# Recommender tower: kernel-weighted pairwise embedding interactions and a three-layer MLP

A Trainium2 kernel in raw Bass, and a series of changes to it. Each change is traced through the code, then its result is given.

For each tile of 128 samples GpSimd gathers 32 embedding fields, Scalar and GpSimd split them into a float32r high part and a low remainder, and the Tensor engine transposes them in quads through `psE`. Over 33 slots the Tensor engine multiplies the quads by the split kernel `kst` into three PSUM slots of `T`, the Vector engine multiplies by the partner embeddings into `prod`, and the products are reduced into `z` by Vector and Scalar or by matmuls into `psZ` followed by a Vector fold. In the first tile the kernel arrives in 33 chunks through the five-slot ring `raw`, which lies in the buffer `mlp` that later holds the MLP weights and activations. The MLP of earlier tiles runs in nine batches that share `psE` (as `psM`) with the transposes, in a software pipeline of two tiles per body. Every order between engines is an explicit semaphore count.

## The inputs

The reference program's inputs, by name, type and shape:

~~~text
dense_ctx: float32 [2048, 16]
ids: int32 [2048, 32]
tbl_0: float32 [1000, 64]
tbl_1: float32 [125000, 64]
tbl_2: float32 [12500, 64]
tbl_3: float32 [1250, 64]
tbl_4: float32 [12500, 64]
tbl_5: float32 [125000, 64]
tbl_6: float32 [1000, 64]
tbl_7: float32 [12500, 64]
tbl_8: float32 [125000, 64]
tbl_9: float32 [1000, 64]
tbl_10: float32 [1000, 64]
tbl_11: float32 [1250, 64]
tbl_12: float32 [12500, 64]
tbl_13: float32 [12500, 64]
tbl_14: float32 [1250, 64]
tbl_15: float32 [1000, 64]
tbl_16: float32 [1250, 64]
tbl_17: float32 [12500, 64]
tbl_18: float32 [1250, 64]
tbl_19: float32 [12500, 64]
tbl_20: float32 [1000, 64]
tbl_21: float32 [1000, 64]
tbl_22: float32 [1000, 64]
tbl_23: float32 [12500, 64]
tbl_24: float32 [1250, 64]
tbl_25: float32 [1250, 64]
tbl_26: float32 [1250, 64]
tbl_27: float32 [1000, 64]
tbl_28: float32 [1250, 64]
tbl_29: float32 [1000, 64]
tbl_30: float32 [1000, 64]
tbl_31: float32 [1000, 64]
W_top1: float32 [512, 512]
b_top1: float32 [512]
W_top2: float32 [512, 256]
b_top2: float32 [256]
W_top3: float32 [256, 1]
L0_rec_kernel: float32 [64, 496, 64]
~~~

## The kernel

This version passes the check below.

~~~python
from contextlib import ExitStack
import concourse.bass as bass
from concourse import mybir
ALU = mybir.AluOpType
ACT = mybir.ActivationFunctionType
AX_X = mybir.AxisListType.X
F32 = mybir.dt.float32
F32R = mybir.dt.float32r
I32 = mybir.dt.int32
U32 = mybir.dt.uint32
P = 128
BANK = 512
QF = 4
SLOT = 16
QUAD_LEADS = (1, 1, 1, 1, 1, 1, 1, 1)
MLP_LEADS = (1, 1, 1, 1, 1, 1, 1, 1, 1)
LOW_AFTER = (1, 2, 3, 5)
WITHIN_AT = {7: 0, 18: 2, 26: 4, 31: 6, 32: 6}
T_RING = 3
SHARED_RING = 3
SUMMED_RING = 2
ACT_PAIRS = 8
K_LEAD, K_STEP = 10, 2
K_AHEAD = 3
MLP_SLOTS = ((0, 5), (0, 10), (0, 16), (0, 22), (0, 29), (1, 5), (1, 10), (1, 16), (1, 22))
GATHER_FROM, GATHER_STEP = 0.5, 0.85
FOLD = 8
KRING = 5
def plan(fields):
    quads = fields // QF
    kinds = [(i, j) for i in range(quads) for j in range(i + 1, quads)]
    for s, i in WITHIN_AT.items():
        kinds.insert(s, (i, None))
    slots, n = [], 0
    for i, j in kinds:
        if j is None:
            quad = [QF * i, QF * i + QF]
            crossing = [(q + a, q + b) for q in quad for a in (0, 1) for b in (2, 3)]
            beside = [(q + a, q + a + 1) for q in quad for a in (0, 2)]
            last = [s for s, x in WITHIN_AT.items() if x == i]
            pairs = crossing + beside if len(last) == 1 else crossing if len(slots) == last[0] else beside
        else:
            pairs = [(QF * i + a, QF * j + b) for a in range(QF) for b in range(QF)]
        slots.append((n, pairs, i, j))
        n += len(pairs)
    assert n == fields * (fields - 1) // 2 and len(slots) % T_RING == 0
    return slots
def runs(pairs):
    out = []
    for m, (i, _) in enumerate(pairs):
        if out and out[-1][0] == i:
            out[-1][2] += 1
        else:
            out.append([i, m, 1])
    return out
def dlrm_tower(nc, dense, ids, tables, W1, b1, W2, b2, W3, KT, out):
    B, DC = dense.shape
    NF = len(tables)
    D = tables[0].shape[1]
    H1, H2 = W2.shape
    TILES = B // P
    BODIES = TILES // 2
    NP = NF * (NF - 1) // 2
    QUADS = NF // QF
    KC = W1.shape[0] // P
    M1, M2 = H1 // P, H2 // P
    PB = 2 * P
    SLOTS = plan(NF)
    NS = len(SLOTS)
    assert NP + DC == KC * P and M1 == KC and D == P // 2 and TILES % 2 == 0
    uses = [[s for s, (_, pairs, _, _) in enumerate(SLOTS) if any(i // QF == q for i, _ in pairs)] for q in range(QUADS)]
    first_use, last_use = [min(x) for x in uses], [max(x) for x in uses]
    ERING = 4
    TR_AT = {1: (0, 2), 3: (0, 3), 8: (0, 4), 14: (0, 5), 20: (0, 6), 24: (0, 7), 27: (1, 0), 31: (1, 1)}
    CAST_AT = {3: (0, 4), 8: (0, 5), 14: (0, 6), 18: (0, 7), 21: (1, 0), 24: (1, 1), 28: (1, 2), 31: (1, 3)}
    START_CAST_AT = {0: 2, 2: 3}
    for s, (ahead, q) in TR_AT.items():
        before = q + QUADS * ahead - ERING
        assert before < 0 or s >= last_use[before]
        assert s < first_use[q] + NS * ahead
    GATHERS_AT = {}
    for q in range(QUADS):
        at = min(s for s, (_, _, i, j) in enumerate(SLOTS) if q in ((i, i + 1) if j is None else (j,)))
        GATHERS_AT.setdefault(at, []).append(q)
    WHOLE = [4, 12, 20]
    HALVED = [0, 8, 16, 24, 28, 30]
    SUMMED = sorted(WHOLE + HALVED)
    SHARED = [s for s in range(NS) if s not in SUMMED]
    assert all(len(SLOTS[s][1]) == SLOT for s in SUMMED)
    assert 2 * len(SUMMED) % SUMMED_RING == 0 and 2 * len(SHARED) % SHARED_RING == 0
    STEPS = D // FOLD
    def place(u, s):
        if s in SHARED:
            return (len(SHARED) * u + SHARED.index(s)) % SHARED_RING
        return SHARED_RING + (len(SUMMED) * u + SUMMED.index(s)) % SUMMED_RING
    def by_slot(items):
        at = {}
        for s, *item in items:
            at.setdefault(s % NS, []).append((s // NS, *item))
        return at
    SUM_AT = by_slot([(k + 3, k) for k in SUMMED])
    FOLD_AT = by_slot([(k + 4, k) for k in SUMMED])
    REDUCE_AT = by_slot([(k + 1 + (k + 1 in SUMMED), k) for k in SHARED])
    PAST = 1 + max(s for at in (SUM_AT, FOLD_AT, REDUCE_AT) for s in at if any(x[0] for x in at[s]))
    MLP = [("z", 1)] + [("layer1", m) for m in range(M1)] + [("layer2", m) for m in range(M2)] + [("layer3", 0), ("z", 0)]
    BATCHES = len(MLP)
    MLP_AT = {at: batch for batch, at in enumerate(MLP_SLOTS)}
    assert len(MLP_AT) == BATCHES and not any(s in TR_AT or s in SUM_AT for _, s in MLP_AT)
    QUAD_EVAC_AT = {(s - lead) % NS: (x[0] - (s < lead), x[1]) for (s, x), lead in zip(TR_AT.items(), QUAD_LEADS)}
    MLP_EVAC_AT = {(u, s - lead): batch for ((u, s), batch), lead in zip(MLP_AT.items(), MLP_LEADS)}
    def quads_before(s):
        return sum(x <= s for x in TR_AT)
    def batches_before(u, s):
        return sum(at < (u, s) for at in MLP_AT)
    ctx = ExitStack()
    with ctx:
        def sb(name, shape, dt):
            return ctx.enter_context(nc.sbuf_tensor(name, shape, dt))
        def sem(name):
            return ctx.enter_context(nc.semaphore(name))
        kst = sb("kst", [P, NP * D], F32R)
        E = sb("E", [P, 2, NF, D], F32)
        nat = sb("nat", [P, 2, QF, 2, D], F32R)
        eA = sb("eA", [P, ERING, QF, P], F32R)
        eB = sb("eB", [P, ERING, QF, P], F32R)
        prod = sb("prod", [P, SHARED_RING + SUMMED_RING, SLOT * D], F32)
        z = sb("z", [P, 2, KC * P], F32)
        mlp = sb("mlp", [P, (KC + M1 + M2) * PB + KC * H1 + M1 * H2], F32)
        mlp_at = 0
        def part(blocks, width):
            nonlocal mlp_at
            mlp_at += blocks * width
            return mlp[:, mlp_at - blocks * width:mlp_at].rearrange("p (k c) -> p k c", k=blocks)
        zT, h1T, h2T, w1, w2 = part(KC, PB), part(M1, PB), part(M2, PB), part(KC, H1), part(M1, H2)
        raw = [mlp[0:D, r * SLOT * D:(r + 1) * SLOT * D] for r in range(KRING)]
        w3 = sb("w3", [P, M2], F32)
        b1c = sb("b1c", [P, M1], F32)
        b2c = sb("b2c", [P, M2], F32)
        identr = sb("identr", [P, P], F32R)
        ident = identr[:, :].bitcast(F32)
        ident_start = z[:, 0, 0:P]
        idx = sb("idx", [P, 2, NF], I32)
        y = sb("y", [1, PB], F32)
        T = ctx.enter_context(nc.psum_tensor("T", [P, T_RING, SLOT * D], F32))
        psE = psM = ctx.enter_context(nc.psum_tensor("psE", [P, BANK], F32))
        psZ = ctx.enter_context(nc.psum_tensor("psZ", [P, SLOT, FOLD], F32))
        idx_in = [sem(f"idx_in{u}") for u in range(2)]
        gathered = [[sem(f"gathered{u}_{q}") for q in range(QUADS)] for u in range(2)]
        dense_in = [sem(f"dense_in{u}") for u in range(2)]
        weights_in = sem("weights_in")
        k_in = [sem(f"k_in{r}") for r in range(KRING)]
        kh_done = sem("kh_done")
        k_done = sem("k_done")
        ident_0 = sem("ident_0")
        ident_1 = sem("ident_1")
        identr_done = sem("identr_done")
        cast_done = sem("cast_done")
        low_done = sem("low_done")
        e_transposed = sem("e_transposed")
        a_done = sem("a_done")
        b_done = [sem(f"b_done{r}") for r in range(ERING)]
        t_ready = sem("t_ready")
        mult_done = sem("mult_done")
        dve_reduced = sem("dve_reduced")
        act_reduced = sem("act_reduced")
        summed = sem("summed")
        folded = sem("folded")
        halved = sem("halved")
        mlp_pe = sem("mlp_pe")
        mlp_act = sem("mlp_act")
        y_out = sem("y_out")
        def share(size):
            return size - ACT_PAIRS * size // SLOT
        def k_cols(s):
            return slice(SLOTS[s][0] * D, (SLOTS[s][0] + len(SLOTS[s][1])) * D)
        def k_before(s, lead):
            upto = [min(NS, lead + K_STEP * x) for x in (s - 1, s)]
            return range(upto[0] if s else 0, upto[1])
        def bodies(eng, body):
            body(0, True, False)
            with eng.Fori(1, BODIES - 1) as b:
                body(b, False, False)
            body(BODIES - 1, False, True)
        def ordinal(b, batch):
            return (b - 1) * BATCHES + 1 + batch
        END = ordinal(BODIES, 0)
        def free_bank(i):
            return T[:, i // 2, i % 2 * BANK:(i % 2 + 1) * BANK]
        def z_read(b, u):
            return ordinal(b, BATCHES - 1) + 1 if u == 0 else ordinal(b + 1, 0) + 1
        block = ctx.enter_context(nc.Block())
        @block.sync
        def _(sp):
            def load_k(c):
                if c >= KRING:
                    sp.wait_ge(k_done, c - KRING + 1)
                sp.dma_start(raw[c % KRING][:, 0:len(SLOTS[c][1]) * D], KT[:, k_cols(c)]).then_inc(k_in[c % KRING], 16)
            def load_idx(t, u):
                sp.dma_start(idx[:, u, :], ids[bass.ts(t, P), :]).then_inc(idx_in[u], 16)
            def load_dense(t, u):
                sp.dma_start(z[:, u, NP:NP + DC], dense[bass.ts(t, P), :]).then_inc(dense_in[u], 16)
            def swap_halves(Q, r):
                sp.wait_ge(a_done, Q + 1)
                sp.dma_start(eB[0:D, r].bitcast(F32), eA[D:P, r].bitcast(F32)).then_inc(b_done[r], 16)
                sp.dma_start(eB[D:P, r].bitcast(F32), eA[0:D, r].bitcast(F32)).then_inc(b_done[r], 16)
            def store_y(b, more=0):
                sp.wait_ge(mlp_act, ordinal(b, BATCHES - 2) + 1 + more)
                sp.dma_start(out[:, bass.ts(b - 1, PB)], y[:, :]).then_inc(y_out, 16)
            load_idx(0, 0)
            for c in range(KRING):
                load_k(c)
            load_idx(1, 1)
            for c in range(KRING, K_LEAD):
                load_k(c)
            swap_halves(0, 0)
            def body(b, first, last):
                for u in range(2):
                    t = 2 * b + u
                    for s in range(NS):
                        if first and u == 0:
                            for c in k_before(s, K_LEAD + KRING):
                                if c >= K_LEAD:
                                    load_k(c)
                            if s == 0:
                                swap_halves(1, 1)
                            if s == 2:
                                load_dense(0, 0)
                                load_dense(1, 1)
                            if s == 13:
                                sp.wait_ge(k_done, NS)
                                sp.dma_start(w1[:, :, :], W1.rearrange("(k p) m -> p k m", p=P)).then_inc(weights_in, 16)
                                sp.dma_start(w2[:, :, :], W2.rearrange("(k p) m -> p k m", p=P)).then_inc(weights_in, 16)
                                sp.dma_start(w3[:, :], W3).then_inc(weights_in, 16)
                                sp.dma_start(b1c[:, :], b1).then_inc(weights_in, 16)
                                sp.dma_start(b2c[:, :], b2).then_inc(weights_in, 16)
                        if s == (12, 30)[u] and not (first and u == 0) and not (last and u == 1):
                            sp.wait_ge(mlp_pe, z_read(b - 1 + u, 1 - u))
                            load_dense(t + 1, 1 - u)
                        if s == 26 and not last:
                            sp.wait_ge(mult_done, NS * t + max(GATHERS_AT) + 1)
                            load_idx(t + 2, u)
                        if s in TR_AT:
                            ahead, q = TR_AT[s]
                            if not (last and u == 1 and ahead):
                                swap_halves(QUADS * (t + ahead) + q, q % ERING)
                        if u == 1 and s == 26 and not first:
                            store_y(b)
            bodies(sp, body)
            store_y(BODIES, 1)
            sp.wait_ge(y_out, 16 * BODIES)
        @block.gpsimd
        def _(pool):
            def gather(u, start, end):
                for f in range(start, end):
                    nc.gpsimd.indirect_dma_start(
                        out=E[:, u, f, :], out_offset=None, in_=tables[f],
                        in_offset=bass.IndirectOffsetOnAxis(ap=idx[:, u, f:f + 1].bitcast(U32), axis=0),
                    ).then_inc(gathered[u][f // QF], 16)
            def low(Q, u, q):
                pool.wait_ge(cast_done, Q + 1)
                nc.gpsimd.tensor_tensor(nat[:, q % 2, :, 1, :], E[:, u, QF * q:QF * q + QF, :],
                                        nat[:, q % 2, :, 0, :].bitcast(F32), ALU.subtract).then_inc(low_done, 1)
            nc.gpsimd.memset(ident_start, 0.0).then_inc(ident_0, 1)
            pool.wait_ge(idx_in[0], 16)
            gather(0, 0, QF)
            pool.wait_ge(ident_0, 1)
            nc.gpsimd.affine_select(out=ident_start, in_=ident_start, compare_op=ALU.not_equal, fill=1.0,
                                    base=0, pattern=[[-1, P]], channel_multiplier=1).then_inc(ident_1, 1)
            for q in range(1, QUADS):
                gather(0, QF * q, QF * q + QF)
                if q in LOW_AFTER:
                    Q = LOW_AFTER.index(q)
                    low(Q, 0, Q)
            def halve(t, u, s):
                pool.wait_ge(mult_done, NS * t + s + 1)
                x = prod[:, place(u, s), :].rearrange("p (n h) -> p n h", h=D)
                nc.gpsimd.tensor_tensor(x[:, :, 0:D // 2], x[:, :, 0:D // 2], x[:, :, D // 2:D], ALU.add).then_inc(halved, 1)
            ORDER = [(k + 1, "halve", k) for k in HALVED] + [(0, "low", (0, 3))]
            ORDER += [(at + 1, "low", which) for at, which in CAST_AT.items() if at + 1 < 28]
            ORDER += [(GATHER_FROM + GATHER_STEP * f, "gather", f) for f in range(NF)]
            ORDER.sort(key=lambda x: x[0])
            def body(b, first, last):
                for u in range(2):
                    t = 2 * b + u
                    more = not (last and u == 1)
                    if not (first and u == 0):
                        low(QUADS * t + 2, u, 2)
                    if more:
                        pool.wait_ge(idx_in[1 - u], 16 * (b + 1 + u))
                        if not (first and u == 0):
                            pool.wait_ge(mult_done, NS * t)
                    for _, what, x in ORDER:
                        if what == "low" and (more or not x[0]) and not (first and u == 0 and x == (0, 3)):
                            low(QUADS * (t + x[0]) + x[1], u ^ x[0], x[1])
                        if what == "gather" and more:
                            gather(1 - u, x, x + 1)
                        if what == "halve" and not (first and u == 0):
                            halve(t, u, x)
            bodies(pool, body)
        @block.scalar
        def _(act):
            def cast_k(cs):
                for c in cs:
                    act.wait_ge(k_in[c % KRING], 16 * (c // KRING + 1))
                    nc.scalar.activation(kst[0:D, k_cols(c)], raw[c % KRING][:, 0:len(SLOTS[c][1]) * D],
                                         ACT.Copy).then_inc(kh_done, 1)
            def cast(Q, b, u, q, start=False):
                act.wait_ge(gathered[u][q], 16 * QF * (b + 1))
                if not start:
                    act.wait_ge(e_transposed, Q - 1)
                nc.scalar.activation(nat[:, q % 2, :, 0, :], E[:, u, QF * q:QF * q + QF, :],
                                     ACT.Copy).then_inc(cast_done, 1)
            def evacuate_quad(Q, q):
                act.wait_ge(e_transposed, Q + 1)
                fields = min(QF, NF - 1 - QF * q)
                nc.scalar.activation(eA[:, q % ERING, 0:fields, :],
                                     psE[:, 0:fields * P].rearrange("p (f b) -> p f b", b=P),
                                     ACT.Copy).then_inc(a_done, 1)
            def mlp_evacuate(b, batch):
                act.wait_ge(mlp_pe, ordinal(b, batch) + 1)
                what, m = MLP[batch]
                if what == "z":
                    last = nc.scalar.activation(zT[:, :, m * P:(m + 1) * P], psM[:, :].rearrange("p (k b) -> p k b", k=KC), ACT.Copy)
                elif what == "layer1":
                    last = nc.scalar.activation(h1T[:, m, :], psM[:, 0:PB], ACT.Relu, bias=b1c[:, m:m + 1])
                elif what == "layer2":
                    last = nc.scalar.activation(h2T[:, m, :], psM[:, 0:PB], ACT.Relu, bias=b2c[:, m:m + 1])
                else:
                    last = nc.scalar.activation(y[:, :], psM[0:1, 0:PB], ACT.Copy)
                last.then_inc(mlp_act, 1)
            def reduce(t, u, s):
                n, size = SLOTS[s][0], len(SLOTS[s][1])
                act.wait_ge(mult_done, NS * t + s + 1)
                for m in range(share(size), size):
                    x = prod[:, place(u, s), m * D:(m + 1) * D]
                    last = nc.scalar.activation(x, x, ACT.Copy, accum_out=z[:, u, n + m:n + m + 1])
                last.then_inc(act_reduced, 1)
            cast_k(range(0, 5))
            cast(0, 0, 0, 0, start=True)
            cast_k(range(5, 8))
            evacuate_quad(0, 0)
            cast_k(range(8, 9))
            cast(1, 0, 0, 1, start=True)
            def body(b, first, last):
                for u in range(2):
                    t = 2 * b + u
                    more = not (last and u == 1)
                    for s in range(NS):
                        if first and u == 0:
                            cast_k(c for c in k_before(s, K_LEAD + K_AHEAD) if c >= 9)
                            if s == 0:
                                evacuate_quad(1, 1)
                            if s in START_CAST_AT:
                                cast(START_CAST_AT[s], 0, 0, START_CAST_AT[s])
                        if s in QUAD_EVAC_AT:
                            ahead, q = QUAD_EVAC_AT[s]
                            if more or not ahead:
                                evacuate_quad(QUADS * (t + ahead) + q, q)
                        if s in CAST_AT:
                            ahead, q = CAST_AT[s]
                            if more or not ahead:
                                bb, uu = (b, u) if not ahead else (b, 1) if u == 0 else (b + 1, 0)
                                cast(QUADS * (t + ahead) + q, bb, uu, q)
                        batch = MLP_EVAC_AT.get((u, s))
                        if first and batch == BATCHES - 1:
                            act.wait_ge(weights_in, 5 * 16)
                        if batch is not None and (batch == BATCHES - 1 or not first):
                            mlp_evacuate(b, batch)
                        if u == 1 and s == 31 and not first:
                            act.wait_ge(y_out, 16 * b)
                        if s == 0 and not (first):
                            act.wait_ge(mlp_pe, z_read(b - 1, u))
                        if s in SHARED:
                            reduce(t, u, s)
            bodies(act, body)
            act.wait_ge(mlp_pe, END + 2)
            nc.scalar.activation(zT[:, :, P:PB], free_bank(0).rearrange("p (k b) -> p k b", k=KC), ACT.Copy).then_inc(mlp_act, 1)
            for m in range(M1):
                last = nc.scalar.activation(h1T[:, m, 0:P], psM[:, m * P:(m + 1) * P], ACT.Relu, bias=b1c[:, m:m + 1])
            last.then_inc(mlp_act, 1)
            for m in range(M1):
                act.wait_ge(mlp_pe, END + 3 + m)
                nc.scalar.activation(h1T[:, m, P:PB], free_bank(1 + m)[:, 0:P], ACT.Relu, bias=b1c[:, m:m + 1]).then_inc(mlp_act, 1)
            for m in range(M2):
                act.wait_ge(mlp_pe, END + 3 + M1 + m)
                nc.scalar.activation(h2T[:, m, :], free_bank((5 + m) % 6)[:, 0:PB], ACT.Relu, bias=b2c[:, m:m + 1]).then_inc(mlp_act, 1)
            act.wait_ge(mlp_pe, END + 3 + M1 + M2)
            nc.scalar.activation(y[:, :], free_bank(1)[0:1, 0:PB], ACT.Copy).then_inc(mlp_act, 1)
        @block.vector
        def _(dve):
            def low_k(c):
                dve.wait_ge(kh_done, c + 1)
                nc.vector.tensor_tensor(kst[D:P, k_cols(c)], raw[c % KRING][:, 0:len(SLOTS[c][1]) * D],
                                        kst[0:D, k_cols(c)].bitcast(F32), ALU.subtract).then_inc(k_done, 1)
            def multiply(b, t, u, s, first):
                _, pairs, i, j = SLOTS[s]
                for q in GATHERS_AT.get(s, []):
                    dve.wait_ge(gathered[u][q], 16 * QF * (b + 1))
                dve.wait_ge(t_ready, NS * t + s + 1)
                early = first and u == 0
                if s in SUMMED:
                    k = SUMMED.index(s)
                    if not (early and k < SUMMED_RING):
                        dve.wait_ge(summed, len(SUMMED) * t + k - SUMMED_RING + 1)
                else:
                    k = SHARED.index(s)
                    if not (early and k < SHARED_RING):
                        before = len(SHARED) * t + k - SHARED_RING + 1
                        dve.wait_ge(act_reduced, before)
                        dve.wait_ge(dve_reduced, before)
                p, t_slot = prod[:, place(u, s), :], T[:, s % T_RING, :]
                if j is not None:
                    last = nc.vector.tensor_tensor(
                        p.rearrange("p (i x) -> p i x", i=QF), t_slot.rearrange("p (i x) -> p i x", i=QF),
                        E[:, u, QF * j:QF * j + QF, :].rearrange("p f h -> p (f h)").unsqueeze(1).broadcast_to([P, QF, QF * D]),
                        ALU.mult)
                else:
                    two = E[:, u, QF * i:QF * i + 2 * QF, :]
                    x = 0
                    if len(pairs) >= SLOT // 2:
                        x = 8 * D
                        last = nc.vector.tensor_tensor(
                            p[:, 0:x].rearrange("p (q i x) -> p q i x", q=2, i=2), t_slot[:, 0:x].rearrange("p (q i x) -> p q i x", q=2, i=2),
                            two.rearrange("p (q f) h -> p q (f h)", q=2)[:, :, 2 * D:4 * D].unsqueeze(2).broadcast_to([P, 2, 2, 2 * D]),
                            ALU.mult)
                    if len(pairs) != SLOT // 2:
                        y = x + QF * D
                        last = nc.vector.tensor_tensor(
                            p[:, x:y].rearrange("p (k h) -> p k h", k=QF), t_slot[:, x:y].rearrange("p (k h) -> p k h", k=QF),
                            two.rearrange("p (k a) h -> p k a h", a=2)[:, :, 1, :], ALU.mult)
                last.then_inc(mult_done, 1)
            def reduce(t, u, s):
                n, size = SLOTS[s][0], len(SLOTS[s][1])
                k = share(size)
                dve.wait_ge(mult_done, NS * t + s + 1)
                nc.vector.tensor_reduce(z[:, u, n:n + k], prod[:, place(u, s), 0:k * D].rearrange("p (n h) -> p n h", h=D),
                                        AX_X, ALU.add).then_inc(dve_reduced, 1)
            def fold(t, u, s):
                n, size = SLOTS[s][0], len(SLOTS[s][1])
                k = SUMMED.index(s)
                dve.wait_ge(summed, len(SUMMED) * t + k + 1)
                nc.vector.tensor_reduce(z[:, u, n:n + size], psZ[:, :, :],
                                        AX_X, ALU.add).then_inc(folded, 1)
            def after_slot(t, u, s, first, past=False):
                for back, k in FOLD_AT.get(s, []):
                    if not (first and back) and not (past and not back):
                        fold(t - back, u ^ back, k)
                for back, k in REDUCE_AT.get(s, []):
                    if not (first and back) and not (past and not back):
                        reduce(t - back, u ^ back, k)
            for c in range(3):
                low_k(c)
            dve.wait_ge(ident_1, 1)
            nc.vector.tensor_copy(identr[:, :], ident_start).then_inc(identr_done, 1)
            def body(b, first, last):
                for u in range(2):
                    t = 2 * b + u
                    for s in range(NS):
                        if first and u == 0:
                            for c in k_before(s, K_LEAD):
                                if c >= 3:
                                    low_k(c)
                        multiply(b, t, u, s, first)
                        if s == 1 and not first:
                            dve.wait_ge(mlp_pe, z_read(b - 1, u))
                        after_slot(t, u, s, first and u == 0)
            bodies(dve, body)
            for s in range(PAST):
                after_slot(TILES, 0, s, False, past=True)
        @block.tensor
        def _(pe):
            def transpose_quad(Q, q, batches=None):
                pe.wait_ge(low_done, Q + 1)
                if not (isinstance(Q, int) and Q == 0):
                    pe.wait_ge(a_done, Q)
                if batches is not None:
                    pe.wait_ge(mlp_act, batches)
                for f in range(min(QF, NF - 1 - QF * q)):
                    last = nc.tensor.transpose(psE[:, f * P:(f + 1) * P].bitcast(F32R),
                                               nat[:, q % 2, f, :, :].rearrange("p a h -> p (a h)"), identr[:, :])
                last.then_inc(e_transposed, 1)
            def products(t, s, first):
                n, pairs = SLOTS[s][0], SLOTS[s][1]
                if first:
                    pe.wait_ge(k_done, s + 1)
                for q in range(QUADS):
                    if first_use[q] == s:
                        pe.wait_ge(b_done[q % ERING], 32 * (QUADS // ERING * t + q // ERING + 1))
                if not (first and s < T_RING):
                    pe.wait_ge(mult_done, NS * t + s - T_RING + 1)
                for i, m, w in runs(pairs):
                    o = T[:, s % T_RING, m * D:(m + w) * D]
                    rhs = kst[:, (n + m) * D:(n + m + w) * D]
                    nc.tensor.matmul(o, eA[:, i // QF % ERING, i % QF, :], rhs, start=True, stop=False)
                    last = nc.tensor.matmul(o, eB[:, i // QF % ERING, i % QF, :], rhs, start=False, stop=True)
                last.then_inc(t_ready, 1)
            def sum_products(t, u, s):
                j = SUMMED.index(s)
                steps = D // FOLD
                if s in HALVED and not (isinstance(t, int) and t == 0):
                    steps //= 2
                    pe.wait_ge(halved, len(HALVED) * (t - 1) + HALVED.index(s) + 1)
                else:
                    pe.wait_ge(mult_done, NS * t + s + 1)
                if not (isinstance(t, int) and t == 0 and j == 0):
                    pe.wait_ge(folded, len(SUMMED) * t + j)
                for k in range(steps):
                    x = prod[:, place(u, s), :].rearrange("p (n h) -> p n h", h=D)[:, :, k * FOLD:(k + 1) * FOLD]
                    last = nc.tensor.matmul(psZ[:, :, :], ident, x, start=(k == 0), stop=(k == steps - 1))
                last.then_inc(summed, 1)
            def transpose_z(t, u, b, bank):
                pe.wait_ge(dve_reduced, len(SHARED) * (t + 1))
                pe.wait_ge(act_reduced, len(SHARED) * (t + 1))
                pe.wait_ge(folded, len(SUMMED) * (t + 1))
                pe.wait_ge(dense_in[u], 16 * (b + 1 if u == 0 else b))
                for k in range(KC):
                    last = nc.tensor.transpose(bank[:, k * P:(k + 1) * P], z[:, u, k * P:(k + 1) * P], ident)
                last.then_inc(mlp_pe, 1)
            def layer(o, w, src, blocks, ready=None):
                for k in range(blocks):
                    if ready is not None:
                        pe.wait_ge(mlp_act, ready + k)
                    last = nc.tensor.matmul(o, w(k), src[:, k, :], start=(k == 0), stop=(k == blocks - 1))
                last.then_inc(mlp_pe, 1)
            def mlp_batch(b, batch, quads):
                what, m = MLP[batch]
                pe.wait_ge(a_done, quads)
                if not (isinstance(b, int) and b == 0):
                    pe.wait_ge(mlp_act, ordinal(b, batch))
                if what == "z":
                    transpose_z(2 * b - m, m, b, psM)
                elif what == "layer1":
                    layer(psM[:, 0:PB], lambda k: w1[:, k, m * P:(m + 1) * P], zT, KC)
                elif what == "layer2":
                    layer(psM[:, 0:PB], lambda k: w2[:, k, m * P:(m + 1) * P], h1T, M1)
                else:
                    layer(psM[0:1, 0:PB], lambda k: w3[:, k:k + 1], h2T, M2)
            pe.wait_ge(identr_done, 1)
            transpose_quad(0, 0)
            transpose_quad(1, 1)
            def body(b, first, last):
                for u in range(2):
                    t = 2 * b + u
                    more = not (last and u == 1)
                    for s in range(NS):
                        products(t, s, first and u == 0)
                        if s in TR_AT:
                            ahead, q = TR_AT[s]
                            if more or not ahead:
                                batches = batches_before(u, s)
                                if first and batches < BATCHES:
                                    batches = None
                                else:
                                    batches = ordinal(b, batches)
                                transpose_quad(QUADS * (t + ahead) + q, q, batches)
                        for back, k in SUM_AT.get(s, []):
                            if not (first and u == 0 and back):
                                sum_products(t - back, u ^ back, k)
                        if (u, s) in MLP_AT:
                            batch = MLP_AT[u, s]
                            if first and batch == BATCHES - 1:
                                pe.wait_ge(weights_in, 5 * 16)
                            if batch == BATCHES - 1 or not first:
                                mlp_batch(b, batch, QUADS * t + 2 + quads_before(s))
            bodies(pe, body)
            def layer1_even(m):
                for k in range(KC):
                    last = nc.tensor.matmul(psM[:, m * P:(m + 1) * P], w1[:, k, m * P:(m + 1) * P], zT[:, k, 0:P],
                                            start=(k == 0), stop=(k == KC - 1))
                return last
            pe.wait_ge(mlp_act, END)
            for m in range(M1 // 2):
                layer1_even(m)
            for s in range(PAST):
                for back, k in SUM_AT.get(s, []):
                    if back:
                        sum_products(TILES - back, 1, k)
            for m in range(M1 // 2, M1):
                last = layer1_even(m)
            last.then_inc(mlp_pe, 1)
            transpose_z(TILES - 1, 1, BODIES, free_bank(0))
            pe.wait_ge(mlp_act, END + 1)
            for m in range(M1):
                layer(free_bank(1 + m)[:, 0:P], lambda k: w1[:, k, m * P:(m + 1) * P], zT[:, :, P:PB], KC)
            for m in range(M2):
                layer(free_bank((5 + m) % 6)[:, 0:PB], lambda k: w2[:, k, m * P:(m + 1) * P], h1T, M1, END + 3)
            layer(free_bank(1)[0:1, 0:PB], lambda k: w3[:, k:k + 1], h2T, M2, END + 3 + M1)
def kernel(**inputs):
    import numpy as np
    import concourse.bacc as bacc
    from concourse.bass_utils import run_bass_kernel_spmd
    nc = bacc.Bacc("TRN2", target_bir_lowering=False, num_devices=1)
    arrays = {}
    def given(name, a):
        a = np.ascontiguousarray(a)
        arrays[name] = a
        return nc.dram_tensor(name, a.shape, mybir.dt.from_np(a.dtype), kind="ExternalInput").ap()
    fields = inputs["ids"].shape[1]
    args = [given(n, inputs[n]) for n in ("dense_ctx", "ids")]
    args.append([given(f"tbl_{f}", inputs[f"tbl_{f}"]) for f in range(fields)])
    order = [i * (fields - 1) - i * (i - 1) // 2 + j - i - 1 for _, pairs, _, _ in plan(fields) for i, j in pairs]
    W1 = np.asarray(inputs["W_top1"])
    args += [given("W_top1", np.concatenate([W1[order], W1[len(order):]])), given("b_top1", np.asarray(inputs["b_top1"]).reshape(-1, P).T),
             given("W_top2", inputs["W_top2"]), given("b_top2", np.asarray(inputs["b_top2"]).reshape(-1, P).T),
             given("W_top3", np.asarray(inputs["W_top3"]).reshape(-1, P).T)]
    k = np.asarray(inputs["L0_rec_kernel"])
    args.append(given("K_T", k.transpose(2, 1, 0)[:, order].reshape(k.shape[2], -1)))
    batch = inputs["ids"].shape[0]
    out = nc.dram_tensor("y_out_dram", (1, batch), F32, kind="ExternalOutput").ap()
    dlrm_tower(nc, *args, out)
    r = run_bass_kernel_spmd(nc, [arrays], core_ids=[0])
    return r.results[0]["y_out_dram"].reshape(batch, 1)
~~~

## The check

Each version is built for the chip and then run in the instruction-level simulator with its race detector on. The run must end, and the outputs must be finite and agree with the reference within bounds. A version can fail by a data race (a PSUM bank conflict among them), a semaphore race, a deadlock, NaN or inf, wrong values, a read of memory that it has not written, or a refusal by the build. The simulator fills memory that was never written with NaN and refuses most reads of bytes that still belong to an earlier tile.

## Change 1, to the kernel above

~~~diff
--- before.py
+++ after.py
@@ -20,8 +20,9 @@
 SHARED_RING = 3
 SUMMED_RING = 2
 ACT_PAIRS = 8
-K_LEAD, K_STEP = 10, 2
+K_LEAD, K_STEP = 11, 2
 K_AHEAD = 3
+K_GPSIMD, K_GPSIMD_AT = 28, 14.9
 MLP_SLOTS = ((0, 5), (0, 10), (0, 16), (0, 22), (0, 29), (1, 5), (1, 10), (1, 16), (1, 22))
 GATHER_FROM, GATHER_STEP = 0.5, 0.85
 FOLD = 8
@@ -72,7 +73,7 @@
     first_use, last_use = [min(x) for x in uses], [max(x) for x in uses]
     ERING = 4
     TR_AT = {1: (0, 2), 3: (0, 3), 8: (0, 4), 14: (0, 5), 20: (0, 6), 24: (0, 7), 27: (1, 0), 31: (1, 1)}
-    CAST_AT = {3: (0, 4), 8: (0, 5), 14: (0, 6), 18: (0, 7), 21: (1, 0), 24: (1, 1), 28: (1, 2), 31: (1, 3)}
+    CAST_AT = {4: (0, 4), 8: (0, 5), 14: (0, 6), 18: (0, 7), 21: (1, 0), 24: (1, 1), 28: (1, 2), 31: (1, 3)}
     START_CAST_AT = {0: 2, 2: 3}
     for s, (ahead, q) in TR_AT.items():
         before = q + QUADS * ahead - ERING
@@ -82,8 +83,8 @@
     for q in range(QUADS):
         at = min(s for s, (_, _, i, j) in enumerate(SLOTS) if q in ((i, i + 1) if j is None else (j,)))
         GATHERS_AT.setdefault(at, []).append(q)
-    WHOLE = [4, 12, 20]
-    HALVED = [0, 8, 16, 24, 28, 30]
+    WHOLE = [4, 12, 16, 20]
+    HALVED = [1, 8, 24, 28, 30]
     SUMMED = sorted(WHOLE + HALVED)
     SHARED = [s for s in range(NS) if s not in SUMMED]
     assert all(len(SLOTS[s][1]) == SLOT for s in SUMMED)
@@ -151,6 +152,7 @@
         k_in = [sem(f"k_in{r}") for r in range(KRING)]
         kh_done = sem("kh_done")
         k_done = sem("k_done")
+        k_done_pool = sem("k_done_pool")
         ident_0 = sem("ident_0")
         ident_1 = sem("ident_1")
         identr_done = sem("identr_done")
@@ -193,7 +195,10 @@
         def _(sp):
             def load_k(c):
                 if c >= KRING:
-                    sp.wait_ge(k_done, c - KRING + 1)
+                    if c - KRING < K_GPSIMD:
+                        sp.wait_ge(k_done, c - KRING + 1)
+                    else:
+                        sp.wait_ge(k_done_pool, c - KRING - K_GPSIMD + 1)
                 sp.dma_start(raw[c % KRING][:, 0:len(SLOTS[c][1]) * D], KT[:, k_cols(c)]).then_inc(k_in[c % KRING], 16)
             def load_idx(t, u):
                 sp.dma_start(idx[:, u, :], ids[bass.ts(t, P), :]).then_inc(idx_in[u], 16)
@@ -227,7 +232,8 @@
                                 load_dense(0, 0)
                                 load_dense(1, 1)
                             if s == 13:
-                                sp.wait_ge(k_done, NS)
+                                sp.wait_ge(k_done, K_GPSIMD)
+                                sp.wait_ge(k_done_pool, NS - K_GPSIMD)
                                 sp.dma_start(w1[:, :, :], W1.rearrange("(k p) m -> p k m", p=P)).then_inc(weights_in, 16)
                                 sp.dma_start(w2[:, :, :], W2.rearrange("(k p) m -> p k m", p=P)).then_inc(weights_in, 16)
                                 sp.dma_start(w3[:, :], W3).then_inc(weights_in, 16)
@@ -275,9 +281,17 @@
                 pool.wait_ge(mult_done, NS * t + s + 1)
                 x = prod[:, place(u, s), :].rearrange("p (n h) -> p n h", h=D)
                 nc.gpsimd.tensor_tensor(x[:, :, 0:D // 2], x[:, :, 0:D // 2], x[:, :, D // 2:D], ALU.add).then_inc(halved, 1)
+            def low_k(quads):
+                pool.wait_ge(low_done, quads)
+                for c in range(K_GPSIMD, NS):
+                    pool.wait_ge(kh_done, c + 1)
+                    nc.gpsimd.tensor_tensor(kst[D:P, k_cols(c)], raw[c % KRING][:, 0:len(SLOTS[c][1]) * D],
+                                            kst[0:D, k_cols(c)].bitcast(F32), ALU.subtract).then_inc(k_done_pool, 1)
+                pool.wait_ge(k_done_pool, NS - K_GPSIMD)
             ORDER = [(k + 1, "halve", k) for k in HALVED] + [(0, "low", (0, 3))]
             ORDER += [(at + 1, "low", which) for at, which in CAST_AT.items() if at + 1 < 28]
             ORDER += [(GATHER_FROM + GATHER_STEP * f, "gather", f) for f in range(NF)]
+            ORDER.append((K_GPSIMD_AT, "k", None))
             ORDER.sort(key=lambda x: x[0])
             def body(b, first, last):
                 for u in range(2):
@@ -292,6 +306,8 @@
                     for _, what, x in ORDER:
                         if what == "low" and (more or not x[0]) and not (first and u == 0 and x == (0, 3)):
                             low(QUADS * (t + x[0]) + x[1], u ^ x[0], x[1])
+                        if what == "k" and first and u == 0:
+                            low_k(4 + sum(at + 1 < K_GPSIMD_AT for at, x in CAST_AT.items() if x[1] >= 4 and not x[0]))
                         if what == "gather" and more:
                             gather(1 - u, x, x + 1)
                         if what == "halve" and not (first and u == 0):
@@ -458,7 +474,7 @@
                     for s in range(NS):
                         if first and u == 0:
                             for c in k_before(s, K_LEAD):
-                                if c >= 3:
+                                if 3 <= c < K_GPSIMD:
                                     low_k(c)
                         multiply(b, t, u, s, first)
                         if s == 1 and not first:
@@ -482,7 +498,10 @@
             def products(t, s, first):
                 n, pairs = SLOTS[s][0], SLOTS[s][1]
                 if first:
-                    pe.wait_ge(k_done, s + 1)
+                    if s < K_GPSIMD:
+                        pe.wait_ge(k_done, s + 1)
+                    else:
+                        pe.wait_ge(k_done_pool, s - K_GPSIMD + 1)
                 for q in range(QUADS):
                     if first_use[q] == s:
                         pe.wait_ge(b_done[q % ERING], 32 * (QUADS // ERING * t + q // ERING + 1))
~~~

It moves the low half of K chunks from K_GPSIMD onward from the Vector engine to a GpSimd low_k counted by k_done_pool, reassigns WHOLE and HALVED, and shifts K_LEAD and one cast. Two things are to be checked: whether low_k's waits on low_done and kh_done complete without a cycle, and whether every reuse of raw and read of kst waits on the semaphore its writer raises.

In the first tile Pool issues six `low` calls ahead of `low_k`: four before `body`, then those at positions 5 and 9 of `ORDER`; 15 is not below 14.9. `quads` is 6, so `pool.wait_ge(low_done, quads)` is supplied. `kh_done` 33 needs the cast of chunk 32 in Scalar slot 10, whose load awaits `k_done` 28, raised by Vector in slot 9. Nothing in that chain awaits `k_done_pool`, so no cycle closes.

An ordinary `low` has Q7 core 4 write partitions 64–79, while `low_k` takes its inputs from partitions 0–63, so that core 0, which reads 0–15, writes 64–79. The Trainium skill's GPSIMD Engine Reference says consecutive Pool instructions are no barrier between cores; the waits for 6 in front and 5 behind separate them.

`load_k` stops at c = 32 and awaits at most `k_done` 28, each count following that chunk's cast and subtraction. The weight loads await `k_done` 28 and `k_done_pool` 5. `products` awaits `k_done` through slot 27, then `k_done_pool` 1 to 5, one per chunk.

Verdict: it passes the check.

Result: the version passed the check.

## Change 2, on top of change 1

~~~diff
--- before.py
+++ after.py
@@ -281,13 +281,11 @@
                 pool.wait_ge(mult_done, NS * t + s + 1)
                 x = prod[:, place(u, s), :].rearrange("p (n h) -> p n h", h=D)
                 nc.gpsimd.tensor_tensor(x[:, :, 0:D // 2], x[:, :, 0:D // 2], x[:, :, D // 2:D], ALU.add).then_inc(halved, 1)
-            def low_k(quads):
-                pool.wait_ge(low_done, quads)
+            def low_k():
                 for c in range(K_GPSIMD, NS):
                     pool.wait_ge(kh_done, c + 1)
                     nc.gpsimd.tensor_tensor(kst[D:P, k_cols(c)], raw[c % KRING][:, 0:len(SLOTS[c][1]) * D],
                                             kst[0:D, k_cols(c)].bitcast(F32), ALU.subtract).then_inc(k_done_pool, 1)
-                pool.wait_ge(k_done_pool, NS - K_GPSIMD)
             ORDER = [(k + 1, "halve", k) for k in HALVED] + [(0, "low", (0, 3))]
             ORDER += [(at + 1, "low", which) for at, which in CAST_AT.items() if at + 1 < 28]
             ORDER += [(GATHER_FROM + GATHER_STEP * f, "gather", f) for f in range(NF)]
@@ -307,7 +305,7 @@
                         if what == "low" and (more or not x[0]) and not (first and u == 0 and x == (0, 3)):
                             low(QUADS * (t + x[0]) + x[1], u ^ x[0], x[1])
                         if what == "k" and first and u == 0:
-                            low_k(4 + sum(at + 1 < K_GPSIMD_AT for at, x in CAST_AT.items() if x[1] >= 4 and not x[0]))
+                            low_k()
                         if what == "gather" and more:
                             gather(1 - u, x, x + 1)
                         if what == "halve" and not (first and u == 0):
~~~

It removes two waits from the GpSimd low_k, the one on low_done before its loop and the one on k_done_pool after it. Two things are to be checked: whether the subtractions share no unordered bytes of kst, raw or nat with the GpSimd instructions around them, and whether each value of k_done_pool that products and the weight loads await implies that those chunks are finished.

`low_k` reads `raw` and `kst[0:D]` and writes `kst[D:P]`; the `low` calls around it use `E` and `nat`, and the gathers fill `E`. No bytes are shared, but partitions are. `low` spans 128 partitions, so Q7 core 4 writes 64–79; `low_k` takes inputs from partitions 0–63, so core 0, which reads 0–15, writes 64–79. The Trainium skill's GPSIMD Engine Reference states that a core starts the next Pool instruction once its own share is done.

The last `low` ahead of the first subtraction is that of quad 5. The only wait left, `kh_done` 29, comes from Scalar slot 8, where `cast_k` precedes the cast of quad 5, so it can be met before that `low` runs. Core 0 can write partitions 64–79 of `kst` while core 4 writes them in `nat`: two cores on one 16-partition group, which the race detector refuses.

`k_done_pool` still rises once per chunk and is awaited as 1 to 5. Behind the loop the `low` of quad 6 is equally unguarded, but Pool reaches it later.

Verdict: it fails with a data race.

Result: the version failed with a data race.

~~~text
RaceCondition: Serialization hazard (Pool instruction with Q7 core 4 writing SBUF partitions 64-79 then Pool instruction with Q7 core 0 writing SBUF partitions 64-79): the earlier instruction is Pool instruction #55 and engine Pool is only synchronized with Pool instructions through #50 when the current instruction issues; two Q7 cores both reading, or both writing, the same 16 SBUF partitions at the same time can corrupt data and hang the Pool engine (seen on trn2 hardware). Make the Pool engine wait for the earlier instruction's completion before it issues the current one.
Earlier instruction:
[cut]
~~~

## Change 3, on top of change 1

~~~diff
--- before.py
+++ after.py
@@ -22,7 +22,7 @@
 ACT_PAIRS = 8
 K_LEAD, K_STEP = 11, 2
 K_AHEAD = 3
-K_GPSIMD, K_GPSIMD_AT = 28, 14.9
+K_GPSIMD, K_GPSIMD_AT = 28, 14.96
 MLP_SLOTS = ((0, 5), (0, 10), (0, 16), (0, 22), (0, 29), (1, 5), (1, 10), (1, 16), (1, 22))
 GATHER_FROM, GATHER_STEP = 0.5, 0.85
 FOLD = 8
@@ -195,10 +195,7 @@
         def _(sp):
             def load_k(c):
                 if c >= KRING:
-                    if c - KRING < K_GPSIMD:
-                        sp.wait_ge(k_done, c - KRING + 1)
-                    else:
-                        sp.wait_ge(k_done_pool, c - KRING - K_GPSIMD + 1)
+                    sp.wait_ge(k_done, c - KRING + 1)
                 sp.dma_start(raw[c % KRING][:, 0:len(SLOTS[c][1]) * D], KT[:, k_cols(c)]).then_inc(k_in[c % KRING], 16)
             def load_idx(t, u):
                 sp.dma_start(idx[:, u, :], ids[bass.ts(t, P), :]).then_inc(idx_in[u], 16)
~~~

It moves the GpSimd low_k slightly later in ORDER and makes load_k wait on k_done alone for every chunk. Two things are to be checked: whether k_done reaches each value load_k awaits and covers the last reader of the raw slot being refilled, and whether low_k at its new position awaits a low_done count that the earlier low calls supply.

`load_k` runs for c up to 32, so `sp.wait_ge(k_done, c - KRING + 1)` asks for at most 28. Vector supplies exactly 28: three before `body`, then chunks 3 to 27, the last in slot 9. The branch on `k_done_pool` in the version it starts from needed c = 33, which `NS` excludes. Slot c % 5 last held chunk c - 5, read by Scalar's cast and Vector's subtraction; the subtraction awaits that cast through `kh_done`, so count c - 4 covers both readers. Chunks 28 to 32 are read by Pool, and the weight loads over them still await `k_done_pool` 5.

Position 14.96 lies behind gather 17 at 14.95 and ahead of the `low` at 15. The sum counts positions 5 and 9, so `quads` is 6, supplied by four `low` calls before `body` and these two. Core 4 writes partitions 64–79 in `low` and core 0 writes them in `low_k`; the wait for 6 in front and the wait for 5 behind keep them apart. Gather 17 fills only `E`.

Verdict: it passes the check.

Result: the version passed the check.

## Change 4, on top of change 1

~~~diff
--- before.py
+++ after.py
@@ -22,7 +22,7 @@
 ACT_PAIRS = 8
 K_LEAD, K_STEP = 11, 2
 K_AHEAD = 3
-K_GPSIMD, K_GPSIMD_AT = 28, 14.9
+K_GPSIMD, K_GPSIMD_AT = 28, 14.96
 MLP_SLOTS = ((0, 5), (0, 10), (0, 16), (0, 22), (0, 29), (1, 5), (1, 10), (1, 16), (1, 22))
 GATHER_FROM, GATHER_STEP = 0.5, 0.85
 FOLD = 8
@@ -287,7 +287,6 @@
                     pool.wait_ge(kh_done, c + 1)
                     nc.gpsimd.tensor_tensor(kst[D:P, k_cols(c)], raw[c % KRING][:, 0:len(SLOTS[c][1]) * D],
                                             kst[0:D, k_cols(c)].bitcast(F32), ALU.subtract).then_inc(k_done_pool, 1)
-                pool.wait_ge(k_done_pool, NS - K_GPSIMD)
             ORDER = [(k + 1, "halve", k) for k in HALVED] + [(0, "low", (0, 3))]
             ORDER += [(at + 1, "low", which) for at, which in CAST_AT.items() if at + 1 < 28]
             ORDER += [(GATHER_FROM + GATHER_STEP * f, "gather", f) for f in range(NF)]
~~~

It moves the GpSimd low_k slightly later in ORDER and drops its closing wait on k_done_pool. Two things are to be checked: whether the GpSimd instructions that follow low_k touch no bytes of kst or raw that its subtractions still use, and whether the waits on k_done_pool in products and before the weight loads order all users of those bytes.

Behind `low_k` at 14.96 the next entry of `ORDER` is the `low` of quad 6 at 15; gather 17 lies at 14.95 and gather 18 at 15.8. That `low` reads `E` and `nat` and writes `nat`, so it touches no byte of `kst` or `raw`. It spans 128 partitions, however, and Q7 core 4 writes 64–79, while in `low_k`, with inputs in partitions 0–63 and output `kst[D:P]`, core 0 reads 0–15 and writes 64–79.

The Trainium skill's GPSIMD Engine Reference states that Pool instructions in sequence do not hold the cores together. The only wait between is `cast_done` 7, raised by Scalar's cast in slot 14, which depends on `gathered` and `e_transposed`.

`k_done_pool` is awaited by `products` from slot 28 and by SP at `s == 13`. Those waits order the readers of `kst` and the weight loads, but neither stands ahead of that cast. Core 0 may still be writing chunk 32 into partitions 64–79 when core 4 starts on them: two cores write one 16-partition group unordered.

Verdict: it fails with a data race.

Result: the version failed with a data race.

~~~text
RaceCondition: Serialization hazard (Pool instruction with Q7 core 0 writing SBUF partitions 64-79 then Pool instruction with Q7 core 4 writing SBUF partitions 64-79): the earlier instruction is Pool instruction #68 and engine Pool is only synchronized with Pool instructions through #55 when the current instruction issues; two Q7 cores both reading, or both writing, the same 16 SBUF partitions at the same time can corrupt data and hang the Pool engine (seen on trn2 hardware). Make the Pool engine wait for the earlier instruction's completion before it issues the current one.
Earlier instruction:
[cut]
~~~

## Change 5, to the kernel above

~~~diff
--- before.py
+++ after.py
@@ -20,9 +20,9 @@
 SHARED_RING = 3
 SUMMED_RING = 2
 ACT_PAIRS = 8
+K_AHEAD = 3
 K_LEAD, K_STEP = 10, 2
-K_AHEAD = 3
-MLP_SLOTS = ((0, 5), (0, 10), (0, 16), (0, 22), (0, 29), (1, 5), (1, 10), (1, 16), (1, 22))
+MLP_SLOTS = ((0, 5), (0, 10), (0, 16), (0, 22), (0, 28), (1, 5), (1, 10), (1, 16), (1, 22))
 GATHER_FROM, GATHER_STEP = 0.5, 0.85
 FOLD = 8
 KRING = 5
@@ -82,8 +82,8 @@
     for q in range(QUADS):
         at = min(s for s, (_, _, i, j) in enumerate(SLOTS) if q in ((i, i + 1) if j is None else (j,)))
         GATHERS_AT.setdefault(at, []).append(q)
-    WHOLE = [4, 12, 20]
-    HALVED = [0, 8, 16, 24, 28, 30]
+    WHOLE = [0, 4, 8, 12, 16, 20, 24, 28]
+    HALVED = [30]
     SUMMED = sorted(WHOLE + HALVED)
     SHARED = [s for s in range(NS) if s not in SUMMED]
     assert all(len(SLOTS[s][1]) == SLOT for s in SUMMED)
~~~

It sums most of the SUMMED slots whole, leaving only slot 30 in HALVED, keeps the SUMMED list itself as it was, and moves one MLP batch from slot 29 to 28. Two things are to be checked: whether sum_products' step counts and waits on halved match what halve does in each tile, and whether a_done and mlp_act keep transpose_quad and the moved batch apart in psE.

`SUMMED` keeps nine slots: 0, 4, 8 and so on to 28, then 30. For the eight in `WHOLE`, `sum_products` awaits `mult_done` and runs 8 steps of `FOLD` = 8 over all 64 columns, and `ORDER` holds no `halve` for them. For slot 30, `halve` runs once per tile from tile 1, so `halved` is t after tile t; the Tensor engine awaits 1·(t − 1) + 0 + 1 = t and takes 4 steps, the 32 columns `halve` wrote. Tile 0 has no `halve` and takes 8 steps.

`psM` is `psE`. The Tensor engine uses it for a quad in slot 27, batch 4 in slot 28 and a quad in slot 31; Scalar drains in slots 26, 27 and 30, the same order. The batch awaits `a_done` 8t + 2 + 7, which includes the slot-27 quad. The slot-31 quad awaits `mlp_act` at `ordinal(b, 5)`, which batch 4's evacuation raises. Scalar's wait in slot 27 needs `products` of slot 28, hence the multiply of slot 25, which needs `act_reduced` only through slot 21. No circle closes.

Verdict: it passes the check.

Result: the version passed the check.

## Change 6, on top of change 1

~~~diff
--- before.py
+++ after.py
@@ -22,7 +22,7 @@
 ACT_PAIRS = 8
 K_LEAD, K_STEP = 11, 2
 K_AHEAD = 3
-K_GPSIMD, K_GPSIMD_AT = 28, 14.9
+K_GPSIMD, K_GPSIMD_AT = 28, 14.96
 MLP_SLOTS = ((0, 5), (0, 10), (0, 16), (0, 22), (0, 29), (1, 5), (1, 10), (1, 16), (1, 22))
 GATHER_FROM, GATHER_STEP = 0.5, 0.85
 FOLD = 8
@@ -474,7 +474,7 @@
                     for s in range(NS):
                         if first and u == 0:
                             for c in k_before(s, K_LEAD):
-                                if 3 <= c < K_GPSIMD:
+                                if c >= 3:
                                     low_k(c)
                         multiply(b, t, u, s, first)
                         if s == 1 and not first:
@@ -498,10 +498,7 @@
             def products(t, s, first):
                 n, pairs = SLOTS[s][0], SLOTS[s][1]
                 if first:
-                    if s < K_GPSIMD:
-                        pe.wait_ge(k_done, s + 1)
-                    else:
-                        pe.wait_ge(k_done_pool, s - K_GPSIMD + 1)
+                    pe.wait_ge(k_done, s + 1)
                 for q in range(QUADS):
                     if first_use[q] == s:
                         pe.wait_ge(b_done[q % ERING], 32 * (QUADS // ERING * t + q // ERING + 1))
~~~

It lets the Vector engine's low_k process every chunk from 3 on and makes products wait on k_done alone, while the GpSimd low_k remains, slightly later in ORDER. Two things are to be checked: whether all writes of kst[D:P] for chunks 28 onward are ordered with each other and with products, and whether the weight loads into mlp follow the last read of raw.

The Vector loop now takes every `c >= 3`, so it subtracts chunks 27 and 28 in slot 9 and chunk 32 in slot 11. Pool's `low_k` still subtracts 28 to 32. Both write `kst[D:P, k_cols(c)]` for chunk 28, and both start on `kh_done` 29. Pool's other wait, `low_done` 6, follows Scalar's cast in slot 8, behind `mult_done` only through slot 7, ahead of Vector's slot 9. Vector never awaits `k_done_pool`, and Pool never awaits `k_done`. The two writes of chunk 28 in `kst` are unordered, which is a race. For the chunks `products` awaits only `k_done`, but in slots 28 to 32 it still reads behind Pool's write, because `transpose_quad` in slot 20 has awaited `low_done` 7, which Pool raises after `low_k`.

The weight loads await `k_done` 28 and `k_done_pool` 5. These cover Pool's reads of `raw`, but Vector's only through chunk 28. Chunks 28 and 29 lie in slots 3 and 4, columns 3072 to 5119, where `w1` and `w2` land. This second fault comes later, because the loads await all five Pool subtractions and the first of those already conflicts.

Verdict: it fails with a data race.

Result: the version failed with a data race.

~~~text
RaceCondition: Single-core race (core 0)
WRITE(kst) without proper synchronization with prior op WRITE(kst) which is DVE instruction #47, but this WRITE is only synchronized with DVE instructions through #40.
Prior Instruction I-3095 : DVE TensorTensor wait:S[kh_done]>=29 out=[dt.float32r@kst_set+2059520:[[31744, 64], [1, 1024]]] in=[dt.float32@mlp_set+3072:[[5632, 64], [1, 1024]], dt.float32@kst_set+27904:[[31744, 64], [1, 1024]]] op=AluOpType.subtract  update:S[k_done]++1
Current Instruction I-561 :  PL TensorTensor wait:S[kh_done]>=29 out=[dt.float32r@kst_set+2059520:[[31744, 64], [1, 1024]]] in=[dt.float32@mlp_set+3072:[[5632, 64], [1, 1024]], dt.float32@kst_set+27904:[[31744, 64], [1, 1024]]] op=AluOpType.subtract  update:S[k_done_pool]++1
~~~
